# A change to a kernel

A Trainium2 kernel in Tile. Each change is traced through the code before it is run; then its result is given, and at the end why.

## The kernel

This version passes the check below.

~~~python
from contextlib import ExitStack
import concourse.bass as bass
import concourse.tile as tile
from concourse import mybir
from concourse._compat import with_exitstack
from concourse.masks import make_identity
F32 = mybir.dt.float32
BF16 = mybir.dt.bfloat16
U32 = mybir.dt.uint32
I32 = mybir.dt.int32
AF = mybir.ActivationFunctionType
ALU = mybir.AluOpType
AX = mybir.AxisListType
PSUM = bass.MemoryType.PSUM
DRAM = bass.MemoryType.DRAM
ET = mybir.EngineType
P = 128
EPS = 1e-5
WKV_EPS = 1e-8
TOP = 4
PAD = 4
RUN = 8
TS = 256
GROUPS = (11, 5)
@with_exitstack
def rwkv_then_routed_experts(
    ctx: ExitStack,
    tc: tile.TileContext,
    x: bass.AP,
    cols: bass.AP,
    w_att: bass.AP,
    w_key: bass.AP,
    w_val: bass.AP,
    w_sel: bass.AP,
    w_exp: bass.AP,
    out: bass.AP,
):
    nc = tc.nc
    B, S, D = x.shape
    F = w_key.shape[-1]
    NE = w_exp.shape[1]
    KC = D // P
    FC = F // P
    TB = 512
    NT = TB // P
    NB = S // TB
    SJ = TS // P
    EW = KC * P + D
    const = ctx.enter_context(tc.tile_pool(name="const", bufs=1))
    keep = ctx.enter_context(tc.tile_pool(name="keep", bufs=1))
    p1 = ctx.enter_context(tc.tile_pool(name="p1", bufs=1))
    p2 = ctx.enter_context(tc.tile_pool(name="p2", bufs=2))
    p3 = ctx.enter_context(tc.tile_pool(name="p3", bufs=3))
    ps_a = ctx.enter_context(tc.tile_pool(name="ps_a", bufs=4, space=PSUM))
    ps_c = ctx.enter_context(tc.tile_pool(name="ps_c", bufs=4, space=PSUM))
    dram = ctx.enter_context(tc.tile_pool(name="dram", bufs=1, space=DRAM))
    blocks = [(b, n) for b in range(B) for n in range(NB)]
    groups, first = [], 0
    for size in GROUPS:
        groups.append(list(range(first, first + size)))
        first += size
    assert first == len(blocks)
    group_of = {i: g for g, members in enumerate(groups) for i in members}
    def load(i):
        b, n = blocks[i]
        xt = p3.tile([P, NT, D], F32, tag="x", name=f"x_{i}")
        nc.sync.dma_start(out=xt, in_=x[b, n * TB : (n + 1) * TB, :].rearrange("(t p) d -> p t d", p=P))
        return xt
    mine = {}
    def fetch_block(i):
        mine[i] = {"x": load(i)}
    fetch_block(0)
    ident = const.tile([P, P], F32, name="ident")
    make_identity(nc, ident)
    nhalf = const.tile([P, NT], F32, name="nhalf")
    nc.gpsimd.memset(nhalf, -0.5)
    csb = const.tile([P, 5, KC], F32, name="csb")
    nc.scalar.dma_start(out=csb, in_=cols)
    att = const.tile([P, 6, KC, D], F32, name="att")
    for m in (1, 2, 3, 0, 4, 5):
        nc.scalar.dma_start(out=att[:, m], in_=w_att[m].rearrange("(c p) e -> p c e", p=P))
    fetch_block(1)
    wkey = const.tile([P, KC, F], F32, name="wkey")
    nc.sync.dma_start(out=wkey, in_=w_key.rearrange("(c p) f -> p c f", p=P))
    wval = const.tile([P, FC, D], F32, name="wval")
    nc.sync.dma_start(out=wval, in_=w_val.rearrange("(c p) d -> p c d", p=P))
    wsel = const.tile([P, KC, NE], F32, name="wsel")
    nc.scalar.dma_start(out=wsel, in_=w_sel.rearrange("(c p) e -> p c e", p=P))
    wexp = const.tile([P, NE, EW], F32, name="wexp")
    def load_experts(part):
        es = slice(part * NE // 4, (part + 1) * NE // 4)
        tc.keep_in_program_order(nc.sync.dma_start(out=wexp[:, es], in_=w_exp[:, es]))
    W_R, W_W, W_K, W_V, W_O, W_REC = range(6)
    edec = const.tile([P, KC], F32, name="edec")
    nc.scalar.activation(edec, csb[:, 4, :], AF.Exp)
    ones = const.tile([P, P], BF16, name="ones")
    nc.gpsimd.memset(ones, 1.0)
    before = const.tile([P, P], BF16, name="before")
    nc.gpsimd.affine_select(
        before, ones, pattern=[[1, P]], compare_op=ALU.is_gt, fill=0.0, base=0, channel_multiplier=-1
    )
    region1, xs, ys, n_tiles, regions = [], [], [], [], []
    for g, members in enumerate(groups):
        gt = len(members) * TB
        r = const.tile([P, NT, NE], F32, name=f"region1_{g}")
        nc.gpsimd.iota(
            r,
            pattern=[[0, NT], [gt + TS, NE]],
            base=TS + 1,
            channel_multiplier=0,
            allow_small_or_imprecise_dtypes=True,
        )
        region1.append(r)
        n_tiles.append(gt * TOP // TS + NE // 2)
        regions.append(NE * (gt + TS))
        xs.append(dram.tile([regions[g] + TS, D], F32, name=f"xs_{g}"))
        ys.append(dram.tile([regions[g] + n_tiles[g] * TS, D], I32, name=f"ys_{g}"))
    tile_no = const.tile([P, 1], F32, name="tile_no")
    nc.gpsimd.iota(
        tile_no, pattern=[[0, 1]], base=0, channel_multiplier=1, allow_small_or_imprecise_dtypes=True
    )
    acc_d = [dram.tile([TB, D], F32, name=f"acc_{i}") for i in range(len(blocks))]
    def apart(kind, g, ins):
        key = f"{kind}_{g}"
        tc.declare_no_dep(ins.ins, group=key, reason="the rows are disjoint")
        tc.add_to_no_dep_group(key, ins.ins)
    def clear(g):
        zeros = p3.tile([P, SJ * D], F32, tag="k2", name=f"zeros_{g}")
        nc.gpsimd.memset(zeros, 0.0)
        front_rows = xs[g][: regions[g], :].rearrange("(e r) d -> e r d", e=NE)[:, :TS, :]
        fills = [
            nc.sync.dma_start(
                out=front_rows.rearrange("e (p j) d -> p e (j d)", j=SJ),
                in_=zeros[:, None, :].to_broadcast([P, NE, SJ * D]),
            ),
            nc.sync.dma_start(
                out=xs[g][regions[g] :, :].rearrange("(p j) d -> p (j d)", j=SJ), in_=zeros
            ),
        ]
        for fill in fills:
            apart("scatter", g, fill)
    def moments(src, i, k):
        mv = p2.tile([P, NT, 2], F32, tag="mv", name=f"mv_{i}_{k}")
        for t in range(NT):
            st = p3.tile([P, 6], F32, tag="st", name=f"st_{i}_{k}_{t}")
            nc.vector.bn_stats(st, src[:, t, :])
            nc.vector.bn_aggr(mv[:, t, :], st)
        return mv
    def rsqrt(var, i, k):
        ve = p2.tile([P, NT], F32, tag="ve", name=f"ve_{i}_{k}")
        nc.gpsimd.tensor_scalar(ve, var, EPS, None, ALU.add)
        rs = p2.tile([P, NT], F32, tag=f"rs_{k}", name=f"rs_{i}_{k}")
        nc.gpsimd.tensor_tensor(rs, ve, nhalf, ALU.pow)
        return rs
    def norm(src, dst, i, k):
        mv = moments(src, i, k)
        rs = rsqrt(mv[:, :, 1], i, k)
        for t in range(NT):
            nc.vector.tensor_scalar(
                dst[:, t, :], src[:, t, :], mv[:, t, 0:1], rs[:, t : t + 1], ALU.subtract, ALU.mult
            )
        return mv, rs
    def transposed(src, c, i, k):
        ps = ps_a.tile([P, TB], F32, tag="a", name=f"tr_{i}_{k}_{c}")
        for t in range(NT):
            nc.tensor.transpose(ps[:, t * P : (t + 1) * P], src[:, t, c * P : (c + 1) * P], ident)
        return ps
    def project(w, rhs, i, k):
        ps = ps_a.tile([P, TB], F32, tag="a", name=f"pj_{i}_{k}")
        for c in range(KC):
            nc.tensor.matmul(ps, w(c), rhs[:, c, :], start=(c == 0), stop=(c == KC - 1))
        return ps
    counted = {}
    routed = {}
    stores = {g: [] for g in range(len(groups))}
    def norm_a(i):
        m = mine[i]
        xa = p2.tile([P, NT, D], F32, tag="xa", name=f"xa_{i}")
        mv, rs = norm(m["x"], xa, i, "a")
        vb = p2.tile([P, NT], F32, tag="vb", name=f"vb_{i}")
        nc.gpsimd.tensor_tensor(vb, rs, rs, ALU.mult)
        nc.gpsimd.tensor_tensor(vb, vb, mv[:, :, 1], ALU.mult)
        m["xa"] = xa
        m["rb"] = rsqrt(vb, i, "b")
    def norm_b(i):
        m = mine[i]
        xn = p2.tile([P, NT, D], F32, tag="xn", name=f"xn1_{i}")
        for t in range(NT):
            tc.keep_in_program_order(
                nc.scalar.activation(xn[:, t, :], m["xa"][:, t, :], AF.Copy, scale=m["rb"][:, t : t + 1])
            )
        m["xn1"] = xn
    def turn_b(i):
        m = mine[i]
        xT = p3.tile([P, KC, TB], F32, tag="xT", name=f"xT1_{i}")
        for c in range(KC):
            ps = transposed(m["xn1"], c, i, "b")
            nc.scalar.activation(
                xT[:, c, :], ps, AF.Identity, bias=csb[:, 1, c : c + 1], scale=csb[:, 0, c : c + 1]
            )
        m["xT1"] = xT
        m["rw"] = p1.tile([P, KC, TB], F32, tag="rw", name=f"rw_{i}")
        m["tail"] = p2.tile([P, 2, KC], F32, tag="tail", name=f"tail_{i}")
    def mix_wk(i, c):
        m = mine[i]
        es = slice(c * P, (c + 1) * P)
        ps = project(lambda k: att[:, W_W, k, es], m["xT1"], i, f"w{c}")
        ek = p2.tile([P, TB], F32, tag="ek", name=f"ek_{i}_{c}")
        nc.scalar.activation(ek, ps, AF.Exp)
        ps = project(lambda k: att[:, W_K, k, es], m["xT1"], i, f"k{c}")
        nc.vector.tensor_tensor(ek, ps, ek, ALU.subtract)
        nc.scalar.activation(ek, ek, AF.Exp)
        m["ek", c] = ek
    def mix_vr(i, c):
        m = mine[i]
        es = slice(c * P, (c + 1) * P)
        ps = project(lambda k: att[:, W_V, k, es], m["xT1"], i, f"v{c}")
        ev = p2.tile([P, TB], F32, tag="ev", name=f"ev_{i}_{c}")
        nc.vector.tensor_tensor(ev, ps, m["ek", c], ALU.mult)
        ps = project(lambda k: att[:, W_R, k, es], m["xT1"], i, f"r{c}")
        nc.scalar.activation(m["rw"][:, c, :], ps, AF.Exp, scale=-1.0)
        m["ev", c] = ev
    def mix_scan(i, c):
        n = blocks[i][1]
        m = mine[i]
        ek, ev, rc, tail = m["ek", c], m["ev", c], m["rw"][:, c, :], m["tail"]
        last = mine[i - 1]["tail"] if n else None
        num0 = last[:, 0, c : c + 1] if n else 0.0
        den0 = last[:, 1, c : c + 1] if n else 0.0
        decay = edec[:, c : c + 1].to_broadcast([P, TB])
        nc.vector.tensor_tensor_scan(ek, decay, ek, den0, ALU.mult, ALU.add)
        nc.vector.tensor_tensor_scan(ev, decay, ev, num0, ALU.mult, ALU.add)
        if n + 1 < NB:
            nc.gpsimd.tensor_copy(tail[:, 0, c : c + 1], ev[:, TB - 1 : TB])
            nc.gpsimd.tensor_copy(tail[:, 1, c : c + 1], ek[:, TB - 1 : TB])
        nc.vector.tensor_scalar(rc, rc, 1.0, None, ALU.add)
        nc.vector.scalar_tensor_tensor(rc, ek, WKV_EPS, rc, ALU.add, ALU.mult)
        nc.vector.reciprocal(rc, rc)
        nc.vector.tensor_tensor(rc, ev, rc, ALU.mult)
    def mix_out(i):
        m = mine[i]
        rw = m["rw"]
        for h in range(NT // 2):
            ps = ps_a.tile([P, 2, D], F32, tag="a", name=f"tm_{i}_{h}")
            for j in range(2):
                t = 2 * h + j
                for c in range(KC):
                    nc.tensor.matmul(
                        ps[:, j, :],
                        rw[:, c, t * P : (t + 1) * P],
                        att[:, W_O, c, :],
                        start=(c == 0),
                        stop=(c == KC - 1),
                    )
            half = m["xa"][:, 2 * h : 2 * h + 2, :]
            nc.vector.tensor_tensor(half, ps, half, ALU.add)
    def scale_shift(src, i, k):
        mv = moments(src, i, k)
        rs = rsqrt(mv[:, :, 1], i, k)
        nb = p2.tile([P, NT], F32, tag=f"nb_{k}", name=f"nb_{i}_{k}")
        nc.gpsimd.tensor_tensor(nb, mv[:, :, 0], rs, ALU.mult)
        nc.gpsimd.tensor_scalar(nb, nb, -1.0, None, ALU.mult)
        return rs, nb
    def apply(src, dst, rs, nb):
        for t in range(NT):
            tc.keep_in_program_order(
                nc.scalar.activation(
                    dst[:, t, :], src[:, t, :], AF.Identity, bias=nb[:, t : t + 1], scale=rs[:, t : t + 1]
                )
            )
    def norm_c(i):
        m = mine[i]
        m["c"] = scale_shift(m["xa"], i, "c")
        nc.gpsimd.tensor_tensor(m["x"], m["x"], m["xa"], ALU.add)
    def apply_c(i):
        m = mine[i]
        m["xn2"] = p2.tile([P, NT, D], F32, tag="xn", name=f"xn2_{i}")
        apply(m["xa"], m["xn2"], *m["c"])
    def turn_c(i):
        m = mine[i]
        xT = p3.tile([P, KC, TB], F32, tag="xT", name=f"xT2_{i}")
        for c in range(KC):
            ps = transposed(m["xn2"], c, i, "c")
            nc.scalar.activation(
                xT[:, c, :], ps, AF.Identity, bias=csb[:, 3, c : c + 1], scale=csb[:, 2, c : c + 1]
            )
        m["xT2"] = xT
    def receptance(i):
        m = mine[i]
        xT = m["xT2"]
        m["sg"] = []
        for h in range(NT // 2):
            ps = ps_a.tile([P, 2, D], F32, tag="a", name=f"rec_{i}_{h}")
            for j in range(2):
                t = 2 * h + j
                for c in range(KC):
                    nc.tensor.matmul(
                        ps[:, j, :],
                        xT[:, c, t * P : (t + 1) * P],
                        att[:, W_REC, c, :],
                        start=(c == 0),
                        stop=(c == KC - 1),
                    )
            sg = p2.tile([P, 2, D], F32, tag="sg", name=f"sg_{i}_{h}")
            nc.scalar.activation(sg, ps, AF.Tanh, scale=0.5)
            m["sg"].append(sg)
        m["cm"] = [ps_c.tile([P, 2, D], F32, tag="c", name=f"cm_{i}_{h}") for h in range(NT // 2)]
    def keys_of(i, f):
        m = mine[i]
        ps = project(lambda k: wkey[:, k, f * P : (f + 1) * P], m["xT2"], i, f"f{f}")
        k2 = p3.tile([P, TB], F32, tag="k2", name=f"k2_{i}_{f}")
        nc.scalar.activation(k2, ps, AF.Relu)
        nc.scalar.activation(k2, k2, AF.Square)
        m["k2", f] = k2
    def values_of(i, f):
        m = mine[i]
        k2 = m.pop(("k2", f))
        for t in range(NT):
            nc.tensor.matmul(
                m["cm"][t // 2][:, t % 2, :],
                k2[:, t * P : (t + 1) * P],
                wval[:, f, :],
                start=(f == 0 and t % 2 == 0),
                stop=(f == FC - 1),
                skip_group_check=True,
            )
    def channel(i, f):
        keys_of(i, f)
        if f:
            values_of(i, f - 1)
    def channel_end(i):
        m = mine[i]
        values_of(i, FC - 1)
        for h in range(NT // 2):
            half = m["x"][:, 2 * h : 2 * h + 2, :]
            sg = m["sg"][h]
            nc.vector.scalar_tensor_tensor(sg, sg, 1.0, m["cm"][h], ALU.add, ALU.mult)
            nc.vector.scalar_tensor_tensor(half, sg, 0.5, half, ALU.mult, ALU.add)
        nc.sync.dma_start(out=acc_d[i].rearrange("(t p) d -> p t d", p=P), in_=m["x"])
    def norm_d(i):
        m = mine[i]
        m["d"] = scale_shift(m["x"], i, "d")
    def apply_d(i):
        m = mine[i]
        m["x3"] = p2.tile([P, NT, D], F32, tag="x3", name=f"x3_{i}")
        apply(m["x"], m["x3"], *m["d"])
    def turn_d(i):
        m = mine[i]
        xT = p3.tile([P, KC, TB], F32, tag="xT", name=f"xT3_{i}")
        for c in range(KC):
            nc.scalar.copy(xT[:, c, :], transposed(m["x3"], c, i, "d"))
        m["xT3"] = xT
    def gates_of(i):
        m = mine[i]
        xT = m["xT3"]
        ps = ps_a.tile([P, NT, NE], F32, tag="a", name=f"lg_{i}")
        for t in range(NT):
            for c in range(KC):
                nc.tensor.matmul(
                    ps[:, t, :],
                    xT[:, c, t * P : (t + 1) * P],
                    wsel[:, c, :],
                    start=(c == 0),
                    stop=(c == KC - 1),
                )
        el = p1.tile([P, NT, NE], F32, tag="el", name=f"el_{i}")
        nc.scalar.activation(el, ps, AF.Exp, scale=-1.0)
        nc.vector.tensor_scalar(el, el, 1.0, None, ALU.add)
        ga = p2.tile([P, NT, NE + PAD], F32, tag="ga", name=f"ga_{i}")
        nc.vector.memset(ga[:, :, NE:], -1.0)
        nc.vector.reciprocal(ga[:, :, :NE], el)
        m8 = p2.tile([P, NT, 8], F32, tag="m8", name=f"m8_{i}")
        rp = p1.tile([P, NT, NE + PAD], F32, tag="rp", name=f"rp_{i}")
        for t in range(NT):
            nc.vector.max(m8[:, t, :], ga[:, t, :])
        nc.vector.memset(m8[:, :, TOP:], -1.0)
        for t in range(NT):
            nc.vector.match_replace(rp[:, t, :], m8[:, t, :], ga[:, t, :], -2.0)
        chosen = p2.tile([P, NT, NE], BF16, tag="chosen", name=f"chosen_{i}")
        nc.vector.tensor_tensor(chosen, ga[:, :, :NE], rp[:, :, :NE], ALU.not_equal)
        m["ga"], m["chosen"] = ga, chosen
    def rows_of(i):
        m = mine[i]
        g = group_of[i]
        chosen = m["chosen"]
        ps = ps_a.tile([P, NT, NE], F32, tag="a", name=f"rank_{i}")
        prior = counted.get(g)
        nc.tensor.matmul(ps, before, chosen, start=True, stop=False, skip_group_check=True)
        for s in range(1, NT):
            nc.tensor.matmul(
                ps[:, s:, :],
                ones,
                chosen[:, : NT - s, :],
                start=False,
                stop=(s == NT - 1 and prior is None),
                skip_group_check=True,
            )
        total = p2.tile([P, NT, NE], BF16, tag="total", name=f"total_{i}")
        if prior is not None:
            nc.tensor.matmul(ps, ones, prior, start=False, stop=True, skip_group_check=True)
        key = p2.tile([P, NT, NE], F32, tag="key", name=f"key_{i}")
        nc.vector.tensor_tensor(key, ps, region1[g], ALU.add)
        nc.vector.tensor_tensor(key, key, chosen, ALU.mult)
        k8 = p2.tile([P, NT, 8], F32, tag="k8", name=f"k8_{i}")
        for t in range(NT):
            nc.vector.max(k8[:, t, :], key[:, t, :])
        row = keep.tile([P, NT, TOP], U32, name=f"row_{i}")
        nc.vector.tensor_scalar(row, k8[:, :, :TOP], -1.0, None, ALU.add)
        chosen_sum = p2.tile([P, NE], F32, tag="csum", name=f"csum_{i}")
        nc.vector.tensor_reduce(chosen_sum, chosen.rearrange("p t e -> p e t"), AX.X, ALU.add)
        if prior is not None:
            nc.vector.tensor_tensor(chosen_sum, chosen_sum, prior[:, 0, :], ALU.add)
        nc.vector.tensor_copy(total, chosen_sum[:, None, :].to_broadcast([P, NT, NE]))
        counted[g] = total
        m["row"], m["key"], m["k8"] = row, key, k8
    waiting = []
    own_names = set()
    def scatter(i):
        waiting.extend((i, t, k) for t in range(NT) for k in range(TOP))
    def behind_others(s):
        own_names.add(s.ins.name)
        for other in reversed(nc.cur_bb.bb.instructions):
            if other.engine == ET.Pool and other.name not in own_names:
                tc.add_manual_dep(
                    s.ins,
                    other.name,
                    mybir.DependencyInfo(mybir.DependencyClass.NoSync, mybir.DependencyReason.DATA),
                    reason="the norms go first",
                )
                return
    def post(count):
        for i, t, k in waiting[:count]:
            m = mine[i]
            g = group_of[i]
            s = nc.gpsimd.indirect_dma_start(
                out=xs[g],
                out_offset=bass.IndirectOffsetOnAxis(ap=m["row"][:, t, k : k + 1], axis=0),
                in_=m["x3"][:, t, :],
                in_offset=None,
            )
            apart("scatter", g, s)
            behind_others(s)
        del waiting[:count]
    def gates_by_row(i):
        m = mine[i]
        eq = p1.tile([P, NT, NE], F32, tag="eq", name=f"eq_{i}")
        gate = keep.tile([P, NT, TOP], F32, name=f"gate_{i}")
        for k in range(TOP):
            nc.vector.tensor_tensor(
                eq, m["key"], m["k8"][:, :, k : k + 1].to_broadcast([P, NT, NE]), ALU.is_equal
            )
            nc.vector.tensor_tensor(eq, eq, m["ga"][:, :, :NE], ALU.mult)
            nc.vector.tensor_reduce(gate[:, :, k], eq, AX.X, ALU.add)
        routed[i] = (m["row"], gate)
    def tile_table(g):
        T = n_tiles[g]
        H = TS // 2
        assert T <= P
        def small(shape, name, dtype=F32):
            return p1.tile([P] + shape, dtype, tag=f"tt_{name}", name=f"{name}_{g}")
        ps = ps_a.tile([P, NE], F32, tag="a", name=f"count_{g}")
        nc.tensor.matmul(ps, ones, counted[g][:, 0, :], start=True, stop=True)
        up = small([NE], "up", I32)
        nc.vector.tensor_scalar(up, ps, float(H - 1), None, ALU.add)
        base = small([NE], "base")
        nc.vector.tensor_tensor(base, ps, region1[g][:, 0, :], ALU.add)
        fh_i = small([2, NE], "fhi", I32)
        nc.vector.tensor_scalar(fh_i[:, 0, :], up, 8, None, ALU.logical_shift_right)
        nc.vector.tensor_scalar(fh_i[:, 1, :], up, 7, 1, ALU.logical_shift_right, ALU.bitwise_and)
        fh = small([2, NE], "fh")
        nc.vector.tensor_copy(fh, fh_i)
        one = small([NE], "one")
        nc.vector.memset(one, 1.0)
        end = small([2, NE], "end")
        for k in range(2):
            nc.vector.tensor_tensor_scan(end[:, k, :], one, fh[:, k, :], 0.0, ALU.mult, ALU.add)
        row = small([2, NE], "row")
        nc.vector.tensor_tensor(row[:, 0, :], end[:, 0, :], fh[:, 0, :], ALU.subtract)
        nc.vector.scalar_tensor_tensor(row[:, 0, :], row[:, 0, :], float(TS), base, ALU.mult, ALU.add)
        nc.vector.scalar_tensor_tensor(
            row[:, 1, :], fh[:, 0, :], float(-TS), base, ALU.mult, ALU.add
        )
        nc.vector.tensor_scalar(row[:, 0, :], row[:, 0, :], float(-TS - 1), None, ALU.add)
        nc.vector.tensor_scalar(row[:, 1, :], row[:, 1, :], float(H - TS - 1), None, ALU.add)
        rise = small([2, NE - 1], "rise")
        nc.vector.tensor_tensor(rise, row[:, :, 1:], row[:, :, : NE - 1], ALU.subtract)
        number = small([3], "number")
        nc.vector.tensor_copy(number[:, 0:1], tile_no)
        for k in range(2):
            nc.vector.tensor_scalar(
                number[:, 1 + k : 2 + k], tile_no, -2.0, float(2 * (T - 1) + k), ALU.mult, ALU.add
            )
        past = small([3, NE], "past")
        for k in range(3):
            nc.vector.tensor_scalar(
                past[:, k, :], end[:, min(k, 1), :], number[:, k : k + 1], None, ALU.is_le
            )
        what = small([2, 3], "what")
        nc.vector.tensor_reduce(what[:, 0, :], past, AX.X, ALU.add)
        nc.vector.tensor_scalar(what[:, 0, :], what[:, 0, :], float(NE - 1), None, ALU.min)
        climb = small([3, NE - 1], "climb")
        for k in range(3):
            nc.vector.tensor_tensor(
                climb[:, k, :], past[:, k, : NE - 1], rise[:, min(k, 1), :], ALU.mult
            )
        nc.vector.tensor_reduce(what[:, 1, :], climb, AX.X, ALU.add)
        for k in range(3):
            nc.vector.tensor_tensor(
                what[:, 1, k : k + 1], what[:, 1, k : k + 1], row[:, min(k, 1), 0:1], ALU.add
            )
        down = small([2], "down")
        nc.vector.tensor_scalar(down[:, 0:1], tile_no, float(TS), None, ALU.mult)
        nc.vector.tensor_scalar(down[:, 1:2], down[:, 0:1], float(H), None, ALU.add)
        nc.vector.tensor_tensor(what[:, 1, 0:1], what[:, 1, 0:1], down[:, 0:1], ALU.subtract)
        live = small([3], "live")
        nc.vector.tensor_scalar(live, past[:, :, NE - 1], -1.0, 1.0, ALU.mult, ALU.add)
        say = small([3, 2], "say")
        nc.vector.tensor_copy(say[:, 0, :], what[:, 0, 1:])
        half = small([2], "half")
        nc.vector.tensor_scalar(half, what[:, 1, 1:], float(-regions[g]), None, ALU.add)
        nc.vector.tensor_tensor(half, half, live[:, 1:], ALU.mult)
        nc.vector.tensor_scalar(say[:, 1, :], half, float(regions[g]), None, ALU.add)
        whole = small([2, 2], "whole")
        nc.vector.tensor_copy(whole, what[:, :, 0:1].to_broadcast([P, 2, 2]))
        nc.vector.tensor_scalar(whole[:, 1, 1:], whole[:, 1, 1:], float(H), None, ALU.add)
        nc.vector.tensor_tensor(whole, whole, say[:, :2, :], ALU.subtract)
        nc.vector.scalar_tensor_tensor(
            say[:, :2, :], whole, live[:, 0:1], say[:, :2, :], ALU.mult, ALU.add
        )
        dead = small([2], "dead")
        nc.vector.tensor_scalar(
            dead, past[:, 1:, NE - 1], past[:, 0, NE - 1 : NE], None, ALU.mult
        )
        nc.vector.tensor_tensor(dead, dead, down, ALU.mult)
        nc.vector.tensor_tensor(say[:, 2, :], say[:, 1, :], dead, ALU.add)
        ps = ps_a.tile([6, P], F32, tag="a", name=f"tr_say_{g}")
        nc.tensor.transpose(ps, say.rearrange("p a b -> p (a b)"), ident)
        table = keep.tile([6, P], I32, name=f"table_{g}")
        nc.vector.tensor_copy(table, ps)
        return table
    WHY = "made from counts that sum to the group's choices"
    def experts(g, pause):
        table = tile_table(g)
        T = n_tiles[g]
        yield
        EXPERT, ROW, PLACE = range(0, 6, 2)
        most = {EXPERT: NE - 1, ROW: regions[g], PLACE: regions[g] + (T - 1) * TS}
        whole_only = T - NE // 2
        ahead = {}
        def value(t, column, half, engine):
            start = t - t % RUN if t < whole_only else t - (t - whole_only) % RUN
            if (start, column, half) not in ahead:
                stop = min(start + RUN, whole_only if t < whole_only else T)
                _, ahead[start, column, half] = nc.values_load_multi_w_load_instructions(
                    table[column + half : column + half + 1, start:stop],
                    engines=[engine],
                    min_val=0,
                    max_val=most[column] + (half * TS // 2 if column == PLACE else 0),
                    skip_runtime_bounds_check_because=WHY,
                )
            return ahead[start, column, half][t - start]
        def parts(t):
            return [(0, 0, SJ)] if t < whole_only else [(j, j, j + 1) for j in range(SJ)]
        def rows(array, at, n):
            return array[bass.ds(at, n * P), :].rearrange("(p j) d -> p j d", j=n)
        def fetch(t):
            xg = p3.tile([P, SJ, D], F32, tag="xg", name=f"xg_{g}_{t}")
            ws = []
            for half, j0, j1 in parts(t):
                at = value(t, ROW, half, ET.SP)
                nc.sync.dma_start(out=xg[:, j0:j1, :], in_=rows(xs[g], at, j1 - j0))
                e = value(t, EXPERT, half, ET.DVE)
                w = p3.tile([P, EW], F32, tag="w", name=f"w_{g}_{t}_{half}")
                nc.vector.tensor_copy(w, wexp[:, bass.ds(e, 1), :])
                ws.append(w)
            return xg, ws
        def turn(t, xg):
            ps = ps_a.tile([P, KC, TS], F32, tag="a", name=f"trx_{g}_{t}")
            for c in range(KC):
                for j in range(SJ):
                    nc.tensor.transpose(
                        ps[:, c, j * P : (j + 1) * P], xg[:, j, c * P : (c + 1) * P], ident
                    )
            xgT = p2.tile([P, KC, TS], F32, tag="xgT", name=f"xgT_{g}_{t}")
            nc.vector.tensor_copy(xgT, ps)
            return xgT
        def hidden(t, xgT, ws):
            ps = ps_a.tile([P, TS], F32, tag="a", name=f"ph_{g}_{t}")
            for w, (_, j0, j1) in zip(ws, parts(t)):
                cols = slice(j0 * P, j1 * P)
                for c in range(KC):
                    nc.tensor.matmul(
                        ps[:, cols],
                        w[:, c * P : (c + 1) * P],
                        xgT[:, c, cols],
                        start=(c == 0),
                        stop=(c == KC - 1),
                    )
            hs = p2.tile([P, TS], F32, tag="hs", name=f"hs_{g}_{t}")
            nc.scalar.activation(hs, ps, AF.Relu)
            return hs
        def result(t, hs, ws):
            ps = ps_c.tile([P, SJ, D], F32, tag="c", name=f"po_{g}_{t}")
            for j in range(SJ):
                w = ws[min(j, len(ws) - 1)]
                nc.tensor.matmul(
                    ps[:, j, :], hs[:, j * P : (j + 1) * P], w[:, KC * P :], start=True, stop=True
                )
            tag = "sg" if g == len(groups) - 1 and t % 2 else "yg"
            yg = p2.tile([P, SJ, D], F32, tag=tag, name=f"yg_{g}_{t}")
            nc.scalar.copy(yg, ps)
            for half, j0, j1 in parts(t):
                at = value(t, PLACE, half, ET.Activation)
                s = nc.scalar.dma_start(
                    out=rows(ys[g], at, j1 - j0), in_=yg[:, j0:j1, :].bitcast(I32)
                )
                apart("store", g, s)
        fetched, turned, made = {}, {}, {}
        AHEAD = 2
        for step in range(T + AHEAD + 1):
            if step < T:
                fetched[step] = fetch(step)
            if step == 0:
                for _ in range(pause):
                    yield
            if 0 <= (t := step - AHEAD + 1) < T:
                turned[t] = turn(t, fetched[t][0])
            if 0 <= (t := step - AHEAD) < T:
                made[t] = hidden(t, turned.pop(t), fetched[t][1])
            if 0 <= (t := step - AHEAD - 1) < T:
                result(t, made.pop(t), fetched.pop(t)[1])
            yield
    def combine(g):
        parts = [(i, t) for i in groups[g] for t in range(NT)]
        got, sums = {}, {}
        def begin(j):
            i, t = parts[j]
            if t == 0:
                sums[i] = p3.tile([P, NT, D], F32, tag="x", name=f"ac_{i}")
                nc.sync.dma_start(out=sums[i], in_=acc_d[i].rearrange("(t p) d -> p t d", p=P))
        def gather(j):
            i, t = parts[j]
            got[j] = []
            tags = ("g", "xn", "xa", "x3")
            g4 = p2.tile([P, TOP, D], F32, tag=tags[j % len(tags)], name=f"g_{i}_{t}")
            for k in range(TOP):
                gk = g4[:, k, :]
                nc.gpsimd.indirect_dma_start(
                    out=gk.bitcast(I32),
                    out_offset=None,
                    in_=ys[g],
                    in_offset=bass.IndirectOffsetOnAxis(ap=routed[i][0][:, t, k : k + 1], axis=0),
                )
                got[j].append(gk)
        def add(j):
            i, t = parts[j]
            ac = sums[i][:, t, :]
            for k, gk in enumerate(got.pop(j)):
                nc.vector.scalar_tensor_tensor(
                    ac, gk, routed[i][1][:, t, k : k + 1], ac, ALU.mult, ALU.add
                )
        def end(j):
            i, t = parts[j]
            b, n = blocks[i]
            last = i == total_blocks - 1
            if last:
                rows = out[b, n * TB + t * P : n * TB + (t + 1) * P, :]
                nc.sync.dma_start(out=rows, in_=sums[i][:, t, :])
            elif t == NT - 1:
                rows = out[b, n * TB : (n + 1) * TB, :].rearrange("(t p) d -> p t d", p=P)
                nc.sync.dma_start(out=rows, in_=sums[i])
        for step in range(len(parts) + 5):
            for piece, late in ((begin, 0), (gather, 1), (add, 4), (end, 5)):
                if 0 <= step - late < len(parts):
                    piece(step - late)
            yield
    total_blocks = len(blocks)
    background = []
    def advance():
        post(2)
        for entry in list(background):
            entry[2] += entry[1]
            while entry[2] >= 1.0:
                entry[2] -= 1.0
                try:
                    next(entry[0])
                except StopIteration:
                    background.remove(entry)
                    break
    def drain():
        while background:
            advance()
    def beside(stream, rate):
        background.append([stream, rate, 0.0])
    def do(piece, i, *args):
        if 0 <= i < total_blocks:
            piece(i, *args)
    def period(i):
        do(norm_d, i - 1)
        if i:
            do(turn_b, i + 1)
            do(apply_c, i)
            do(mix_wk, i + 1, 0)
        advance()
        do(turn_c, i)
        if i:
            do(mix_vr, i + 1, 0)
        advance()
        do(apply_d, i - 1)
        do(fetch_block, i + 2)
        do(receptance, i)
        advance()
        do(channel, i, 0)
        if i:
            do(mix_scan, i + 1, 0)
        advance()
        if i:
            do(mix_wk, i + 1, 1)
        do(turn_d, i - 1)
        advance()
        do(channel, i, 1)
        advance()
        if i:
            do(mix_vr, i + 1, 1)
        advance()
        do(gates_of, i - 1)
        do(channel, i, 2)
        do(mix_scan, i + 1, 1)
        advance()
        do(channel, i, 3)
        advance()
        do(rows_of, i - 1)
        do(scatter, i - 1)
        do(channel, i, 4)
        advance()
        do(mix_out, i + 1)
        do(norm_c, i + 1)
        advance()
        do(channel, i, 5)
        do(norm_a, i + 2)
        advance()
        do(channel, i, 6)
        advance()
        do(channel, i, 7)
        do(gates_by_row, i - 1)
        advance()
        do(channel_end, i)
        do(norm_b, i + 2)
        advance()
    STEPS = 16
    norm_a(0)
    norm_b(0)
    turn_b(0)
    mix_wk(0, 0)
    mix_vr(0, 0)
    norm_a(1)
    mix_wk(0, 1)
    mix_scan(0, 0)
    mix_vr(0, 1)
    norm_b(1)
    mix_scan(0, 1)
    turn_b(1)
    clear(0)
    mix_wk(1, 0)
    mix_vr(1, 0)
    mix_out(0)
    norm_c(0)
    mix_wk(1, 1)
    mix_vr(1, 1)
    apply_c(0)
    mix_scan(1, 0)
    for i in range(total_blocks + 1):
        if i == len(groups[0]) + 1:
            post(len(waiting))
            beside(experts(0, 4), 90 / (STEPS * 4))
        period(i)
        if i == 0:
            clear(1)
        if 1 <= i < 5:
            load_experts(i - 1)
    post(len(waiting))
    drain()
    beside(combine(0), 0.65)
    beside(experts(1, 0), 1)
    drain()
    beside(combine(1), 1)
    drain()
def kernel(
    L0_attn_x, L0_attn_ln1_g, L0_attn_ln1_b, L0_attn_ln2_g, L0_attn_ln2_b, L0_attn_Wr, L0_attn_Ww,
    L0_attn_Wk, L0_attn_Wv, L0_attn_Wo, L0_attn_time_decay, L0_attn_time_first, L0_attn_Wkey,
    L0_attn_Wval, L0_attn_Wrec, L0_ffn_expert_sel, L0_ffn_keys, L0_ffn_values,
):
    import numpy as np
    import concourse.bacc as bacc
    from concourse.bass_utils import run_bass_kernel_spmd
    a = np.asarray
    x = a(L0_attn_x)
    D = x.shape[-1]
    vectors = (L0_attn_ln1_g, L0_attn_ln1_b, L0_attn_ln2_g, L0_attn_ln2_b, L0_attn_time_decay)
    weights = (L0_attn_Wr, L0_attn_Ww, L0_attn_Wk, L0_attn_Wv, L0_attn_Wo, L0_attn_Wrec)
    keys = a(L0_ffn_keys)
    NE, _, ES = keys.shape
    given = {
        "x": x,
        "cols": np.stack([a(v) for v in vectors]).reshape(len(vectors), D // P, P).transpose(2, 0, 1),
        "w_att": np.stack([a(w).T for w in weights]),
        "w_key": a(L0_attn_Wkey).T,
        "w_val": a(L0_attn_Wval).T,
        "w_sel": a(L0_ffn_expert_sel).T,
        "w_exp": np.concatenate(
            [
                keys.reshape(NE, D // P, P, ES).transpose(2, 0, 1, 3).reshape(P, NE, -1),
                a(L0_ffn_values).transpose(1, 0, 2),
            ],
            axis=-1,
        ),
    }
    nc = bacc.Bacc("TRN2", target_bir_lowering=False, num_devices=1)
    arrays, args = {}, []
    for name, v in given.items():
        v = np.ascontiguousarray(v)
        arrays[f"in_{name}"] = v
        args.append(nc.dram_tensor(f"in_{name}", v.shape, mybir.dt.from_np(v.dtype), kind="ExternalInput").ap())
    args.append(nc.dram_tensor("out_0", x.shape, F32, kind="ExternalOutput").ap())
    with tile.TileContext(nc) as tc:
        rwkv_then_routed_experts(tc, *args)
    r = run_bass_kernel_spmd(nc, [arrays], core_ids=[0])
    return r.results[0]["out_0"]
~~~

## The check

Each version is built for the chip and then run in the instruction-level simulator with its race detector on. The run must end, and the outputs must be finite and agree with the reference within bounds. A version can fail by a data race, a semaphore race, a deadlock, NaN or inf, wrong values, a read of memory that it has not written, or a refusal by the build. The simulator fills memory that was never written with NaN and refuses most reads of bytes that still belong to an earlier tile. Tile gives a tile its slot at its first write; tiles of one tag take their slots in the order in which the code first writes them, while other ready work may be reordered; a deadlock over slots is found when the kernel is built.

## Change 1, to the kernel above

~~~diff
--- before.py
+++ after.py
@@ -19,6 +19,8 @@
 WKV_EPS = 1e-8
 TOP = 4
 PAD = 4
+TAGS = 8
+NOWHERE = float(1 << 20)
 RUN = 8
 TS = 256
 GROUPS = (11, 5)
@@ -45,6 +47,7 @@
     NT = TB // P
     NB = S // TB
     SJ = TS // P
+    DX = D + TAGS
     EW = KC * P + D
     const = ctx.enter_context(tc.tile_pool(name="const", bufs=1))
     keep = ctx.enter_context(tc.tile_pool(name="keep", bufs=1))
@@ -113,11 +116,19 @@
         region1.append(r)
         n_tiles.append(gt * TOP // TS + NE // 2)
         regions.append(NE * (gt + TS))
-        xs.append(dram.tile([regions[g] + TS, D], F32, name=f"xs_{g}"))
-        ys.append(dram.tile([regions[g] + n_tiles[g] * TS, D], I32, name=f"ys_{g}"))
+        xs.append(dram.tile([regions[g] + TS, DX], F32, name=f"xs_{g}"))
+        ys.append(dram.tile([gt * TOP, D], F32, name=f"ys_{g}"))
     tile_no = const.tile([P, 1], F32, name="tile_no")
     nc.gpsimd.iota(
         tile_no, pattern=[[0, 1]], base=0, channel_multiplier=1, allow_small_or_imprecise_dtypes=True
+    )
+    place = const.tile([P, NT], F32, name="place")
+    nc.gpsimd.iota(
+        place,
+        pattern=[[TOP * P, NT]],
+        base=0,
+        channel_multiplier=TOP,
+        allow_small_or_imprecise_dtypes=True,
     )
     acc_d = [dram.tile([TB, D], F32, name=f"acc_{i}") for i in range(len(blocks))]
     def apart(kind, g, ins):
@@ -125,18 +136,23 @@
         tc.declare_no_dep(ins.ins, group=key, reason="the rows are disjoint")
         tc.add_to_no_dep_group(key, ins.ins)
     def clear(g):
-        zeros = p3.tile([P, SJ * D], F32, tag="k2", name=f"zeros_{g}")
+        zeros = p3.tile([P, DX], F32, tag="k2", name=f"zeros_{g}")
         nc.gpsimd.memset(zeros, 0.0)
+        nc.gpsimd.memset(zeros[:, D : D + 1], NOWHERE)
         front_rows = xs[g][: regions[g], :].rearrange("(e r) d -> e r d", e=NE)[:, :TS, :]
-        fills = [
-            nc.sync.dma_start(
-                out=front_rows.rearrange("e (p j) d -> p e (j d)", j=SJ),
-                in_=zeros[:, None, :].to_broadcast([P, NE, SJ * D]),
-            ),
-            nc.sync.dma_start(
-                out=xs[g][regions[g] :, :].rearrange("(p j) d -> p (j d)", j=SJ), in_=zeros
-            ),
-        ]
+        fills = []
+        for j in range(SJ):
+            fills.append(
+                nc.sync.dma_start(
+                    out=front_rows[:, j * P : (j + 1) * P, :].rearrange("e p d -> p e d"),
+                    in_=zeros[:, None, :].to_broadcast([P, NE, DX]),
+                )
+            )
+            fills.append(
+                nc.sync.dma_start(
+                    out=xs[g][regions[g] + j * P : regions[g] + (j + 1) * P, :], in_=zeros
+                )
+            )
         for fill in fills:
             apart("scatter", g, fill)
     def moments(src, i, k):
@@ -265,7 +281,7 @@
         for t in range(NT):
             tc.keep_in_program_order(
                 nc.scalar.activation(
-                    dst[:, t, :], src[:, t, :], AF.Identity, bias=nb[:, t : t + 1], scale=rs[:, t : t + 1]
+                    dst[:, t, :D], src[:, t, :], AF.Identity, bias=nb[:, t : t + 1], scale=rs[:, t : t + 1]
                 )
             )
     def norm_c(i):
@@ -342,7 +358,7 @@
         m["d"] = scale_shift(m["x"], i, "d")
     def apply_d(i):
         m = mine[i]
-        m["x3"] = p2.tile([P, NT, D], F32, tag="x3", name=f"x3_{i}")
+        m["x3"] = p2.tile([P, NT, DX], F32, tag="x3", name=f"x3_{i}")
         apply(m["x"], m["x3"], *m["d"])
     def turn_d(i):
         m = mine[i]
@@ -404,7 +420,11 @@
         k8 = p2.tile([P, NT, 8], F32, tag="k8", name=f"k8_{i}")
         for t in range(NT):
             nc.vector.max(k8[:, t, :], key[:, t, :])
-        row = keep.tile([P, NT, TOP], U32, name=f"row_{i}")
+        nc.vector.tensor_scalar(
+            m["x3"][:, :, D], place, float(groups[g].index(i) * TB * TOP), None, ALU.add
+        )
+        nc.vector.tensor_copy(m["x3"][:, :, D + 1 :], k8[:, :, : TAGS - 1])
+        row = p2.tile([P, NT, TOP], U32, tag="row", name=f"row_{i}")
         nc.vector.tensor_scalar(row, k8[:, :, :TOP], -1.0, None, ALU.add)
         chosen_sum = p2.tile([P, NE], F32, tag="csum", name=f"csum_{i}")
         nc.vector.tensor_reduce(chosen_sum, chosen.rearrange("p t e -> p e t"), AX.X, ALU.add)
@@ -451,13 +471,22 @@
             )
             nc.vector.tensor_tensor(eq, eq, m["ga"][:, :, :NE], ALU.mult)
             nc.vector.tensor_reduce(gate[:, :, k], eq, AX.X, ALU.add)
-        routed[i] = (m["row"], gate)
+        routed[i] = gate
     def tile_table(g):
         T = n_tiles[g]
         H = TS // 2
         assert T <= P
+        scratch = p2.tile([P, NT * D], F32, tag="xn", name=f"scratch_{g}")
+        taken = [0]
         def small(shape, name, dtype=F32):
-            return p1.tile([P] + shape, dtype, tag=f"tt_{name}", name=f"{name}_{g}")
+            size = 1
+            for n in shape:
+                size *= n
+            words = size // 2 if dtype == BF16 else size
+            part = scratch[:, taken[0] : taken[0] + words]
+            taken[0] += words
+            part = part if dtype == F32 else part.bitcast(dtype)
+            return part.rearrange("p (a b) -> p a b", a=shape[0]) if len(shape) == 2 else part
         ps = ps_a.tile([P, NE], F32, tag="a", name=f"count_{g}")
         nc.tensor.matmul(ps, ones, counted[g][:, 0, :], start=True, stop=True)
         up = small([NE], "up", I32)
@@ -514,7 +543,7 @@
         nc.vector.tensor_tensor(what[:, 1, 0:1], what[:, 1, 0:1], down[:, 0:1], ALU.subtract)
         live = small([3], "live")
         nc.vector.tensor_scalar(live, past[:, :, NE - 1], -1.0, 1.0, ALU.mult, ALU.add)
-        say = small([3, 2], "say")
+        say = small([2, 2], "say")
         nc.vector.tensor_copy(say[:, 0, :], what[:, 0, 1:])
         half = small([2], "half")
         nc.vector.tensor_scalar(half, what[:, 1, 1:], float(-regions[g]), None, ALU.add)
@@ -523,28 +552,30 @@
         whole = small([2, 2], "whole")
         nc.vector.tensor_copy(whole, what[:, :, 0:1].to_broadcast([P, 2, 2]))
         nc.vector.tensor_scalar(whole[:, 1, 1:], whole[:, 1, 1:], float(H), None, ALU.add)
-        nc.vector.tensor_tensor(whole, whole, say[:, :2, :], ALU.subtract)
+        nc.vector.tensor_tensor(whole, whole, say, ALU.subtract)
         nc.vector.scalar_tensor_tensor(
-            say[:, :2, :], whole, live[:, 0:1], say[:, :2, :], ALU.mult, ALU.add
+            say, whole, live[:, 0:1], say, ALU.mult, ALU.add
         )
-        dead = small([2], "dead")
-        nc.vector.tensor_scalar(
-            dead, past[:, 1:, NE - 1], past[:, 0, NE - 1 : NE], None, ALU.mult
-        )
-        nc.vector.tensor_tensor(dead, dead, down, ALU.mult)
-        nc.vector.tensor_tensor(say[:, 2, :], say[:, 1, :], dead, ALU.add)
-        ps = ps_a.tile([6, P], F32, tag="a", name=f"tr_say_{g}")
+        stride = len(groups[g]) * TB + TS
+        diag = small([2, P], "diag", BF16)
+        ps = ps_a.tile([P, 2, P], F32, tag="a", name=f"all_{g}")
+        for k in range(2):
+            nc.vector.tensor_scalar(diag[:, k, :], ident, say[:, 0, k : k + 1], None, ALU.mult)
+        nc.tensor.matmul(ps, ones, diag, start=True, stop=True)
+        limit = p1.tile([P, 2, P], F32, tag="limit", name=f"limit_{g}")
+        nc.vector.tensor_scalar(limit, ps, float(stride), float(stride + TS // 2), ALU.mult, ALU.add)
+        ps = ps_a.tile([4, P], F32, tag="a", name=f"tr_say_{g}")
         nc.tensor.transpose(ps, say.rearrange("p a b -> p (a b)"), ident)
-        table = keep.tile([6, P], I32, name=f"table_{g}")
+        table = keep.tile([4, P], I32, name=f"table_{g}")
         nc.vector.tensor_copy(table, ps)
-        return table
+        return table, limit
     WHY = "made from counts that sum to the group's choices"
     def experts(g, pause):
-        table = tile_table(g)
+        table, limit = tile_table(g)
         T = n_tiles[g]
         yield
-        EXPERT, ROW, PLACE = range(0, 6, 2)
-        most = {EXPERT: NE - 1, ROW: regions[g], PLACE: regions[g] + (T - 1) * TS}
+        EXPERT, ROW = range(0, 4, 2)
+        most = {EXPERT: NE - 1, ROW: regions[g]}
         whole_only = T - NE // 2
         ahead = {}
         def value(t, column, half, engine):
@@ -555,20 +586,20 @@
                     table[column + half : column + half + 1, start:stop],
                     engines=[engine],
                     min_val=0,
-                    max_val=most[column] + (half * TS // 2 if column == PLACE else 0),
+                    max_val=most[column],
                     skip_runtime_bounds_check_because=WHY,
                 )
             return ahead[start, column, half][t - start]
         def parts(t):
             return [(0, 0, SJ)] if t < whole_only else [(j, j, j + 1) for j in range(SJ)]
-        def rows(array, at, n):
-            return array[bass.ds(at, n * P), :].rearrange("(p j) d -> p j d", j=n)
         def fetch(t):
-            xg = p3.tile([P, SJ, D], F32, tag="xg", name=f"xg_{g}_{t}")
+            xg = p3.tile([P, SJ, DX], F32, tag="xg", name=f"xg_{g}_{t}")
             ws = []
             for half, j0, j1 in parts(t):
                 at = value(t, ROW, half, ET.SP)
-                nc.sync.dma_start(out=xg[:, j0:j1, :], in_=rows(xs[g], at, j1 - j0))
+                n = j1 - j0
+                source = xs[g][bass.ds(at, n * P), :].rearrange("(p j) d -> p j d", j=n)
+                nc.sync.dma_start(out=xg[:, j0:j1, :], in_=source)
                 e = value(t, EXPERT, half, ET.DVE)
                 w = p3.tile([P, EW], F32, tag="w", name=f"w_{g}_{t}_{half}")
                 nc.vector.tensor_copy(w, wexp[:, bass.ds(e, 1), :])
@@ -583,6 +614,18 @@
                     )
             xgT = p2.tile([P, KC, TS], F32, tag="xgT", name=f"xgT_{g}_{t}")
             nc.vector.tensor_copy(xgT, ps)
+            later = p2.tile([P, SJ, TOP], F32, tag="later", name=f"later_{g}_{t}")
+            nc.vector.tensor_tensor(
+                later,
+                xg[:, :, D + 1 : D + 1 + TOP],
+                limit[:, :, t : t + 1].to_broadcast([P, SJ, TOP]),
+                ALU.is_gt,
+            )
+            order = p2.tile([P, SJ], F32, tag="order", name=f"order_{g}_{t}")
+            nc.vector.tensor_reduce(order, later, AX.X, ALU.add)
+            to = p3.tile([P, SJ], U32, tag="to", name=f"to_{g}_{t}")
+            nc.vector.tensor_tensor(to, order, xg[:, :, D], ALU.add)
+            sent[t] = to
             return xgT
         def hidden(t, xgT, ws):
             ps = ps_a.tile([P, TS], F32, tag="a", name=f"ph_{g}_{t}")
@@ -606,15 +649,20 @@
                 nc.tensor.matmul(
                     ps[:, j, :], hs[:, j * P : (j + 1) * P], w[:, KC * P :], start=True, stop=True
                 )
-            tag = "sg" if g == len(groups) - 1 and t % 2 else "yg"
-            yg = p2.tile([P, SJ, D], F32, tag=tag, name=f"yg_{g}_{t}")
+            yg = p3.tile([P, SJ, D], F32, tag="yg", name=f"yg_{g}_{t}")
             nc.scalar.copy(yg, ps)
-            for half, j0, j1 in parts(t):
-                at = value(t, PLACE, half, ET.Activation)
-                s = nc.scalar.dma_start(
-                    out=rows(ys[g], at, j1 - j0), in_=yg[:, j0:j1, :].bitcast(I32)
+            to = sent.pop(t)
+            for j in range(SJ):
+                s = nc.gpsimd.indirect_dma_start(
+                    out=ys[g],
+                    out_offset=bass.IndirectOffsetOnAxis(ap=to[:, j : j + 1], axis=0),
+                    in_=yg[:, j, :],
+                    in_offset=None,
+                    bounds_check=len(groups[g]) * TB * TOP - 1,
+                    oob_is_err=False,
                 )
                 apart("store", g, s)
+        sent = {}
         fetched, turned, made = {}, {}, {}
         AHEAD = 2
         for step in range(T + AHEAD + 1):
@@ -640,24 +688,17 @@
                 nc.sync.dma_start(out=sums[i], in_=acc_d[i].rearrange("(t p) d -> p t d", p=P))
         def gather(j):
             i, t = parts[j]
-            got[j] = []
-            tags = ("g", "xn", "xa", "x3")
-            g4 = p2.tile([P, TOP, D], F32, tag=tags[j % len(tags)], name=f"g_{i}_{t}")
-            for k in range(TOP):
-                gk = g4[:, k, :]
-                nc.gpsimd.indirect_dma_start(
-                    out=gk.bitcast(I32),
-                    out_offset=None,
-                    in_=ys[g],
-                    in_offset=bass.IndirectOffsetOnAxis(ap=routed[i][0][:, t, k : k + 1], axis=0),
-                )
-                got[j].append(gk)
+            g4 = p2.tile([P, TOP, D], F32, tag="g", name=f"g_{i}_{t}")
+            first = TOP * (groups[g].index(i) * TB + t * P)
+            rows = ys[g][first : first + TOP * P, :].rearrange("(p k) d -> p k d", k=TOP)
+            nc.sync.dma_start(out=g4, in_=rows)
+            got[j] = [g4[:, k, :] for k in range(TOP)]
         def add(j):
             i, t = parts[j]
             ac = sums[i][:, t, :]
             for k, gk in enumerate(got.pop(j)):
                 nc.vector.scalar_tensor_tensor(
-                    ac, gk, routed[i][1][:, t, k : k + 1], ac, ALU.mult, ALU.add
+                    ac, gk, routed[i][:, t, k : k + 1], ac, ALU.mult, ALU.add
                 )
         def end(j):
             i, t = parts[j]
@@ -669,8 +710,8 @@
             elif t == NT - 1:
                 rows = out[b, n * TB : (n + 1) * TB, :].rearrange("(t p) d -> p t d", p=P)
                 nc.sync.dma_start(out=rows, in_=sums[i])
-        for step in range(len(parts) + 5):
-            for piece, late in ((begin, 0), (gather, 1), (add, 4), (end, 5)):
+        for step in range(len(parts) + 3):
+            for piece, late in ((begin, 0), (gather, 1), (add, 2), (end, 3)):
                 if 0 <= step - late < len(parts):
                     piece(step - late)
             yield
@@ -772,15 +813,15 @@
     for i in range(total_blocks + 1):
         if i == len(groups[0]) + 1:
             post(len(waiting))
-            beside(experts(0, 4), 90 / (STEPS * 4))
+            beside(experts(0, 4), 107 / (STEPS * 3))
+        if i == total_blocks - 1:
+            beside(combine(0), 0.5)
         period(i)
         if i == 0:
             clear(1)
         if 1 <= i < 5:
             load_experts(i - 1)
     post(len(waiting))
-    drain()
-    beside(combine(0), 0.65)
     beside(experts(1, 0), 1)
     drain()
     beside(combine(1), 1)
~~~

### Trace

1. The diff, in order.
   - Constants `TAGS`, `NOWHERE`; `DX = D + TAGS`.
   - `xs` gets DX columns; `ys` becomes `[gt * TOP, D]` F32; new const `place`.
   - `clear`: zeros `[P, DX]` on tag k2, four fills per group.
   - `apply` writes `:D`; `x3` is DX wide; `rows_of` writes columns D onward; `row` moves to p2.
   - `tile_table`: scratch on tag xn, no PLACE, new `diag`, PSUM `all`, `limit`, a 4-row table.
   - `experts`: xg is DX wide; new `later`, `order`, `to`; yg on p3; indirect stores on gpsimd.
   - `combine`: plain sync load of g4, lateness 1, 2, 3.
   - Schedule: `experts(0, 4)` at rate 107/48; `combine(0)` beside at i = 15, rate 0.5; the `drain()` before it is removed.

2. Sizes. One PSUM tile `[P, 2, D]` and eight channel calls suggest D = 256, KC = 2, F = 1024. `GROUPS` gives 16 blocks of 512 tokens, so gt = 5632 and 2560. NE is not printed. T = 88 + NE/2 for group 0.

3. Does the space sum say anything about NE? The old kernel in bytes per partition, for NE = 32:
   - const: att 12288, wkey 8192, wval 8192, wexp 65536, rest about 2400, total about 96600;
   - p2: xa, xn, x3, g at 8192 each, ek, ev, sg, yg, xgT at 4096 each, hs 2048, small about 4300, total about 59600;
   - p3: x and xT 12288 each, k2, xg, w 6144 each, st 96, total 43104;
   - p1 about 8200, keep about 3100.

   This is about 210500 against about 208 KiB, the Trainium skill's usable figure. NE = 16 would leave over 30 KiB, which the tag sharing (`"sg" if ...`, scratch in xn) would not need; NE = 64 does not fit. Also 107 = T + AHEAD + 1 exactly when T = 104. NE = 32 is an inference, though a strong one.

4. Does the new version still fit? Added: yg 2048, limit 1024, x3 256, xg 96, small ones about 250. Removed: about 2500 of `tt_` tiles and 1024 of kept rows, with row costing 128 in p2. The total moves by roughly 300 bytes at most, below the estimated 2.5 KB of room. Padding is not printed, so a small doubt stays.

5. Does the scratch hold its pieces? For NE = 32: 224 words through `one`, 414 through `rise`, 513 through `past`, 612 through `climb`, 627 through `whole`, plus 128 words for `diag` in BF16: 755 of 1024. The slot: at advance 1 of period 12, scratch takes the one of xn1_13, whose reader `turn_b(13)` has been written. No cycle appears.

6. Is `order` the right index? `limit` is (e+1)·stride + 128; ones times diag copies say[t, 0, k] to every partition, and 0..31 is exact in BF16. Keys of a later expert start at (e+1)·stride + TS + 1, above the limit, and keys of e end at (e+1)·stride. The k8 values descend, so the count equals k. `place` is 4p + 512t plus the block's offset, which agrees with `"(p k) d -> p k d"`. Padding rows carry 1048576 and are dropped by `bounds_check`. The addressing holds.

7. Are the tags written before the scatter reads x3? `apply_d` fills `:D`; `rows_of` writes column D and the seven from D + 1; `scatter` follows. All 264 columns are defined. `turn_d` reads only `:256`. Slots of `to`: turn(t+2) precedes result(t), three live, bufs 3. Enough.

8. Do ac tiles wait on live x tiles? ac_0 takes x_13's slot, ac_1 x_14's after `apply_d(14)`. ac_2 is first written at combine step 8, overall advance 18 from i = 15, which is period 16's third; `end(3)`, ac_0's last access, and `apply_d(15)`, x_15's last reader, are both written before it. Closed by that order.

9. With the drain gone, is every store to `ys[0]` written before the first load? Tile derives dependencies from program order, so a load traced before a store becomes the earlier access, and the store waits for the load instead. `period` holds 15 `advance()` calls, not `STEPS` = 16: after mix_wk, mix_vr, receptance, mix_scan, turn_d, channel 1, mix_vr 1, mix_scan 1, channel 3, channel 4, norm_c, norm_a, channel 6, gates_by_row, norm_b.

10. `experts(0, 4)` yields once after the table, four times in the pause, then T + 3 times: 112 for T = 104. Yield n is the end of step n − 6. Periods 12 to 14 give 45 advances, 45 · 2.229 = 100.3, so 100 calls are done when combine starts.

11. In period 15: advance 2 brings experts to 104 calls and combine to step 0 (`begin`). Advance 4 brings experts to floor(49 · 2.229) = 109, the end of step 103, so result(100) is the last written. The same advance runs combine step 1, `gather(0)`, reading ys rows 0..511. Results 101, 102 and 103 are written only at advances 5 and 6.

12. Do tiles 101..103 hold rows that `gather(0)` needs? `number` is −2t + 206 + k, so they hold half slots 4,5, 2,3 and 0,1: the first six experts with a half tile. An expert has one when its count modulo 256 lies in 1..128, about half of 32, so these six are live in general. Whole tiles are cut from the region's end downward; the half tile lies at `base - TS*fh + H - TS - 1`, the lowest rows. Those are the first ranks, tokens of block 0. The first 128 tokens make 512 choices, about 16 per expert, so rows among 0..511 are still unwritten.

13. What arrives? `ys[0]` is a DRAM tile with no initial fill, so those rows hold NaN. If the load went through, `add(0)` would put gk·gate into ac and `end` would send it to `out`. The stores of 101..103 come after the load, ordered as a write after a read, so no race is seen. `gather(1)`, at advance 6, follows experts' call 113 and is sound.

14. Were NE 16, experts would need 104 calls, reached at advance 2, and `gather(0)` at advance 4 would be safe. The verdict rests on NE = 32 from step 3.

15. Weighing: addressing, slots and space appear to close. The early `gather(0)` is fixed by program order, hence present on every schedule, and reads unwritten DRAM rows. The forecast is NaN in block 0's sums, with G the nearest other name for it.

Verdict before the run: it produces NaN or inf (chance of passing: 27 in 100).

### Result

The version produced NaN or inf.

~~~text
NonfiniteError: ys_0_114 has 22016 nan elements, 16.796875%
~~~

## Trying a fix

Steps 11 to 13 hold: `gather(0)` precedes results 101 to 103. `ys_0_114` names `ys_0`; 22016 NaN elements are 86 rows of 256, 16.796875% of 512 rows. The repair must hold `combine(g)` until `experts(g)` has written every store, whatever the rates.

~~~diff
--- before.py
+++ after.py
@@ -189,4 +189,5 @@
     counted = {}
     routed = {}
+    stored = set()
     stores = {g: [] for g in range(len(groups))}
     def norm_a(i):
@@ -679,4 +680,5 @@
                 result(t, made.pop(t), fetched.pop(t)[1])
             yield
+        stored.add(g)
     def combine(g):
         parts = [(i, t) for i in groups[g] for t in range(NT)]
@@ -711,4 +713,6 @@
                 rows = out[b, n * TB : (n + 1) * TB, :].rearrange("(t p) d -> p t d", p=P)
                 nc.sync.dma_start(out=rows, in_=sums[i])
+        while g not in stored:
+            yield
         for step in range(len(parts) + 3):
             for piece, late in ((begin, 0), (gather, 1), (add, 2), (end, 3)):
~~~

Call 113 of `experts(0, 4)` marks group 0 at advance 6 of period 15, before `combine(0)` runs there. So `begin(0)` falls at advance 6 and `gather(0)` at advance 8, after all 104 results. Group 1 is already drained first. No tile is added, and the tag x tiles are only requested later, which favours their slots. What remains is a fault in addressing or bounds that the NaN may have hidden. Chance of passing: 88 in 100.

The patched version passed the check.

The pass bears out the cause: held behind `stored`, `combine(0)` is traced after every store into `ys[0]`, and no second fault shows. The patched version was not run on a chip. It cures the fault at any rate. By the trace's counts it gives up two early `combine(0)` calls of overlap; `begin(0)` waits too, though it needs only `acc_d`. `combine(1)` was already safe behind `drain()`. Call 113 rests on the inferred T = 104.

## Why change 1 failed

The deciding rule comes from how Tile derives dependencies, in trace order: a load traced ahead of a store is not made to wait for it. The kernel before the change had `drain()` before `beside(combine(0), 0.65)`, so every store was traced first. The output on a chip could be wrong too: it would add whatever bytes the DRAM held, times the gates, into `out`.

The trace in hindsight. Steps 9 to 13 decided it, and their counts recompute. Step 4 has a false figure: "xg 96" should be 192 bytes (8 words × 2 × 4 bytes × 3 slots); the growth is still far below the estimated room. Step 12's 16 choices per expert is an average, and 96 rows for six experts is near the 86 of the message. Its "tokens of block 0" is loose: a half tile can hold up to 128 ranks, while block 0 gives an expert about 64, so later ranks can come from block 1; the rows that `gather(0)` needs are not affected. NE = 32 in step 3 was inferred from unprinted shapes. The result fits D = 256 and NE = 32, and it shows that the version builds within space. In step 8, the advance at which ac_2 takes its slot moves in the patched version from 18 to 22, still in period 16 and after `apply_d(15)`.

To carry over. When a `drain()` between a storing stream and a loading stream gives way to rates, count the real `advance()` calls and check that every store of rows that a load reads is traced before that load. Where the stored rows are known only at run time, as here, that means the last store before the first load of the same DRAM tile.
